# A change to a kernel

A Trainium2 kernel in raw Bass. Each change is traced through the code before it is run; then its result is given, and at the end why.

## The inputs

From the reference program:

~~~python
kernel_name = 'mk_decoder_postln_d1_seqx_r4_54f300'
~~~

The reference program's inputs, by name, type and shape:

~~~text
x: float32 [1, 2048, 256]
ctx_1024: float32 [1, 1601, 256]
L0_attn_wq: float32 [256, 256]
L0_attn_bq: float32 [256]
L0_attn_wk: float32 [256, 256]
L0_attn_bk: float32 [256]
L0_attn_wv: float32 [256, 256]
L0_attn_bv: float32 [256]
L0_attn_wo: float32 [256, 256]
L0_attn_bo: float32 [256]
L0_xattn_learnable_matrix: float32 [256, 256]
L0_ffn_shared_w1: float32 [1024, 256]
L0_ffn_shared_w2: float32 [256, 1024]
L0_ffn_experts_w1: float32 [8, 1024, 256]
L0_ffn_experts_w2: float32 [8, 256, 1024]
L0_ffn_gate_w: float32 [8, 256]
~~~

## The kernel

This version passes the check below. Parts that the changes do not touch are left out, as marked.

~~~python
import numpy as np
import concourse.bass as bass
from concourse import mybir
from contextlib import ExitStack
S = 2048
D = 256
H = 16
DH = D // H
CTX = 1601
HID = 1024
NE = 8
P = 128
DC = D // P
NT = S // P
QB = 512
NQ = S // QB
TPQ = QB // P
HC = HID // P
CT = (CTX + P - 1) // P
CLAST = CTX - (CT - 1) * P
EPS = 1e-5
NEG = -1.0e30
WSCALE = 256.0
SLOTS = 4
MROW = 96
ZROW = SLOTS * DH
NSTACK = 4
QUADS = [(qb, 4 * k) for qb in range(NQ) for k in range(qb + 1)]
NQUAD = len(QUADS)
PIECES = [(t, c, min(QB, (t + 1) * P - c)) for t in range(NT) for c in range(0, (t + 1) * P, QB)]
NPIECE = len(PIECES)
PIECES_OF_QUAD = [5, 5, 5, 5, 4, 4, 4, 4, 4, 0]
assert sum(PIECES_OF_QUAD) == NPIECE and len(PIECES_OF_QUAD) == NQUAD
VW = 32
def decoder_layer(nc, x, xT, ctx_n, ctxT, wq, wk, wv, wo, b_qk, bv, bo, lm, w1T, w2T, gT, out):
    f32, f16, bf16, u32 = mybir.dt.float32, mybir.dt.float16, mybir.dt.bfloat16, mybir.dt.uint32
    ALU = mybir.AluOpType
    ACT = mybir.ActivationFunctionType
    X = mybir.AxisListType.X
    q_split = nc.dram_tensor("q_split", (2, D, S), f16).ap()
    k_split = nc.dram_tensor("k_split", (2, D, S), f16).ap()
    whole = ExitStack()
    with whole:
        def keep(name, shape, dt):
            return whole.enter_context(nc.sbuf_tensor(name, shape, dt))
# ... lines 46 to 52 left out
        attn = keep("attn", [P, NT, DH + D], f32)
        with ExitStack() as two:
            values = two.enter_context(nc.sbuf_tensor("values", [P, H, NT, VW], f32))
            qstack = two.enter_context(nc.sbuf_tensor("qstack", [P, NSTACK, S], f16))
            kstack = two.enter_context(nc.sbuf_tensor("kstack", [P, NSTACK, S], f16))
            project(nc, f32, f16, ALU, ACT, x, xT, ctx_n, ctxT, wq, wk, wv, wo, b_qk, bv, bo, lm, gT,
                    q_split, k_split, res, wo_split, xm, gate_split, bo_rows, ident32, eps_col,
                    attn, values, qstack, kstack)
            attend(nc, f32, f16, bf16, ALU, ACT, X, q_split, k_split, ident32, attn, values, qstack, kstack)
        with ExitStack() as three:
            x2T = three.enter_context(nc.sbuf_tensor("x2T", [P, 2, DC, S], f16))
            gates = three.enter_context(nc.sbuf_tensor("gates", [P, NT, NE + 1], f32))
            mix(nc, f32, f16, u32, ALU, ACT, res, attn, wo_split, xm, gate_split, bo_rows, ident32,
                eps_col, x2T, gates)
            feed_forward(nc, f32, f16, ALU, ACT, res, x2T, gates, eps_col, w1T, w2T, out)
def project(nc, f32, f16, ALU, ACT, x, xT, ctx_n, ctxT, wq, wk, wv, wo, b_qk, bv, bo, lm, gT,
            q_split, k_split, res, wo_split, xm, gate_split, bo_rows, ident32, eps_col,
            attn, values, qstack, kstack):
    es = ExitStack()
    with es:
        def sb(name, shape, dt):
            return es.enter_context(nc.sbuf_tensor(name, shape, dt))
        def sem(name):
            return es.enter_context(nc.semaphore(name))
# ... lines 77 to 90 left out
        proj = [es.enter_context(nc.psum_tensor(f"proj{i}", [P, QB], f32)) for i in range(2)]
        vps = [es.enter_context(nc.psum_tensor(f"vps{i}", [P, D], f32)) for i in range(2)]
        tps = [es.enter_context(nc.psum_tensor(f"tps{i}", [P, D], f32)) for i in range(2)]
        mps = es.enter_context(nc.psum_tensor("mps", [P, DC, D], f32))
# ... lines 95 to 104 left out
        def _(sp):
            for c in range(DC):
                sp.dma_start(xT_sb[:, c, :], xT[c * P:(c + 1) * P, :]).then_inc(xT_in, 16)
            for n, w in enumerate((wq, wk, wv, wo)):
                sp.dma_start(w_in[:, n], w.rearrange("(c p) n -> p c n", p=P)).then_inc(w_loaded, 16)
            sp.dma_start(res[:], x.rearrange("(t p) d -> p t d", p=P)).then_inc(res_in, 16)
            for q in range(NQ):
                for n in range(4):
                    sp.wait_ge(qk_lo, 4 * q + n + 1)
                    what, c = n // 2, n % 2
                    for half in range(2):
                        sp.dma_start((q_split, k_split)[what][half, c * P:(c + 1) * P, q * QB:(q + 1) * QB],
                                     qk16[:, n, half, :]).then_inc(qk_stored[n], 16)
            sp.wait_ge(res_in, 16)
            for n in range(4):
                sp.wait_ge(qk_stored[n], 16 * 2 * NQ)
        @block.scalar
        def _(act):
            nc.scalar.dma_start(b_cols[:], b_qk).then_inc(small_in, 16)
            nc.scalar.dma_start(g_in[:], gT.rearrange("(c p) n -> p c n", p=P)).then_inc(small_in, 16)
            nc.scalar.dma_start(bo_rows[:], bo.partition_broadcast(P)).then_inc(small_in, 16)
            nc.scalar.dma_start(bv_rows[:], bv.partition_broadcast(P)).then_inc(small_in, 16)
            for c in range(DC):
                nc.scalar.dma_start(ctxT_sb[:, c, :], ctxT[c * P:(c + 1) * P, :]).then_inc(ctx_in, 16)
            nc.scalar.dma_start(lm_sb[:], lm.rearrange("(c p) n -> p c n", p=P)).then_inc(ctx_in, 16)
            nc.scalar.dma_start(ctx_sb[:, 0:CT - 1, :], ctx_n[0:(CT - 1) * P, :].rearrange("(t p) d -> p t d", p=P)).then_inc(ctx_in, 16)
            nc.scalar.dma_start(ctx_sb[0:CLAST, CT - 1, :], ctx_n[(CT - 1) * P:CTX, :]).then_inc(ctx_in, 16)
            act.wait_ge(small_in, 16 * 4)
            nc.scalar.activation(bq_scaled[:], b_cols[:, 0], ACT.Copy, scale=0.25).then_inc(bias_scaled, 1)
            act.wait_ge(bias_scaled, 1)
            for g in range(4 * NQ):
                what, c = (g % 4) // 2, g % 2
                act.wait_ge(qk_ready, g + 1)
                if g >= 2:
                    act.wait_ge(qk_lo, g - 1)
                nc.scalar.activation(qk32[:, g % 2], proj[g % 2][:], ACT.Identity,
                                     bias=bq_scaled[:, c:c + 1] if what == 0 else b_cols[:, 1, c:c + 1],
                                     scale=DH ** -0.5 if what == 0 else 1.0).then_inc(qk_copied, 1)
            for t in range(CT):
                n = P if t < CT - 1 else CLAST
                act.wait_ge(t_ready, t + 1)
                nc.scalar.activation(t_act[0:n, t], tps[t % 2][0:n], ACT.Gelu).then_inc(t_done, 1)
        @block.gpsimd
        def _(pool):
            nc.gpsimd.memset(ident32[:], 0.0).then_inc(pool_zeroed, 1)
            nc.gpsimd.memset(eps_col[:], EPS).then_inc(pool_done, 1)
            nc.gpsimd.memset(values[:, :, :, DH:VW], 0.0).then_inc(pool_zeroed, 1)
            pool.wait_ge(pool_zeroed, 2)
            nc.gpsimd.affine_select(out=ident32[:], in_=ident32[:], compare_op=ALU.not_equal, fill=1.0,
                                    base=0, pattern=[[-1, P]], channel_multiplier=1).then_inc(pool_done, 1)
            nc.gpsimd.memset(values[:, :, :, DH:DH + 1], 1.0).then_inc(pool_done, 1)
            pool.wait_ge(pool_done, 3)
        @block.vector
        def _(dve):
            def split(hi, lo, whole_, n):
                nc.vector.tensor_copy(hi, whole_).then_inc(hi_done, 1)
                dve.wait_ge(hi_done, n)
                nc.vector.tensor_tensor(lo, whole_, hi, ALU.subtract).then_inc(split_done, 1)
            nc.vector.memset(kstack[ZROW:P], 0.0).then_inc(stacks_set, 1)
            nc.vector.memset(qstack[ZROW:P], 0.0).then_inc(stacks_set, 1)
            dve.wait_ge(stacks_set, 1)
            nc.vector.memset(kstack[MROW:MROW + 1], 1.0).then_inc(stacks_set, 1)
            dve.wait_ge(w_loaded, 16 * 4)
            for n in range(2):
                split(w_split[:, n, 0], w_split[:, n, 1], w_in[:, n], n + 1)
            dve.wait_ge(xT_in, 16 * DC)
            for q in range(NQ):
                cols = slice(q * QB, (q + 1) * QB)
                split(x_split[:, 0, :, cols], x_split[:, 1, :, cols], xT_sb[:, :, cols], 3 + q)
            split(w_split[:, 2, 0], w_split[:, 2, 1], w_in[:, 2], 3 + NQ)
            split(wo_split[:, 0], wo_split[:, 1], w_in[:, 3], 4 + NQ)
            dve.wait_ge(small_in, 16 * 4)
            split(gate_split[:, 0], gate_split[:, 1], g_in[:], 5 + NQ)
            for g in range(4 * NQ):
                dve.wait_ge(qk_copied, g + 1)
                if g >= 4:
                    dve.wait_ge(qk_stored[g % 4], 32 * (g // 4))
                nc.vector.tensor_copy(qk16[:, g % 4, 0], qk32[:, g % 2]).then_inc(qk_hi, 1)
                dve.wait_ge(qk_hi, g + 1)
                nc.vector.tensor_tensor(qk16[:, g % 4, 1], qk32[:, g % 2], qk16[:, g % 4, 0],
                                        ALU.subtract).then_inc(qk_lo, 1)
            for t in range(NT):
                dve.wait_ge(v_ready, t + 1)
                nc.vector.tensor_tensor(values[:, :, t, 0:DH], vps[t % 2][:].rearrange("p (h d) -> p h d", d=DH),
                                        bv_rows[:].rearrange("p (h d) -> p h d", d=DH), ALU.add).then_inc(v_done, 1)
            dve.wait_ge(m_ready, 1)
            nc.vector.tensor_copy(xm[:], mps[:]).then_inc(m_copied, 1)
        @block.tensor
        def _(pe):
            products = [(0, 0), (0, 1), (1, 0)]
            for g in range(4 * NQ):
                q, what, c = g // 4, (g % 4) // 2, g % 2
                pe.wait_ge(split_done, 3 + q)
                if g >= 2:
                    pe.wait_ge(qk_copied, g - 1)
                n = 0
                for k in range(DC):
                    for a, b in products:
                        mm = nc.tensor.matmul(proj[g % 2][:], w_split[:, what, a, k, c * P:(c + 1) * P],
                                              x_split[:, b, k, q * QB:(q + 1) * QB], start=(n == 0), stop=(n == 5))
                        n += 1
                mm.then_inc(qk_ready, 1)
            pe.wait_ge(split_done, 3 + NQ)
            for t in range(NT):
                if t >= 2:
                    pe.wait_ge(v_done, t - 1)
                n = 0
                for k in range(DC):
                    for a, b in products:
                        mm = nc.tensor.matmul(vps[t % 2][:], x_split[:, a, k, t * P:(t + 1) * P],
                                              w_split[:, 2, b, k], start=(n == 0), stop=(n == 5))
                        n += 1
                mm.then_inc(v_ready, 1)
            pe.wait_ge(ctx_in, 16 * 5)
            for t in range(CT):
                n = P if t < CT - 1 else CLAST
                if t >= 2:
                    pe.wait_ge(t_done, t - 1)
                for k in range(DC):
                    mm = nc.tensor.matmul(tps[t % 2][0:n], ctxT_sb[:, k, t * P:t * P + n], lm_sb[:, k],
                                          start=(k == 0), stop=(k == DC - 1))
                mm.then_inc(t_ready, 1)
            for c in range(DC):
                for t in range(CT):
                    n = P if t < CT - 1 else CLAST
                    pe.wait_ge(t_done, t + 1)
                    mm = nc.tensor.matmul(mps[:, c], t_act[0:n, t, c * P:(c + 1) * P], ctx_sb[0:n, t],
                                          start=(t == 0), stop=(t == CT - 1))
            mm.then_inc(m_ready, 1)
def attend(nc, f32, f16, bf16, ALU, ACT, X, q_split, k_split, ident32, attn, values, qstack, kstack):
    es = ExitStack()
    with es:
        def sb(name, shape, dt):
            return es.enter_context(nc.sbuf_tensor(name, shape, dt))
        def sem(name):
            return es.enter_context(nc.semaphore(name))
        ident16 = sb("ident16", [P, P], bf16)
        hide_keys = sb("hide_keys", [P, P], bf16)
        hide_queries = sb("hide_queries", [P, P], bf16)
        zeros16 = sb("zeros16", [P, P], bf16)
        ones16 = sb("ones16", [P, QB], bf16)
        fold = sb("fold", [P, VW], f32)
        probs = sb("probs", [P, 2, TPQ * QB], f32)
# ... lines 248 to 253 left out
        scores = [es.enter_context(nc.psum_tensor(f"scores{i}", [P, 2 * QB], f32)) for i in range(2)]
        piece = [es.enter_context(nc.psum_tensor(f"piece{i}", [P, QB], f32)) for i in range(2)]
        acc = es.enter_context(nc.psum_tensor("acc", [P, QB], f32))
        misc = es.enter_context(nc.psum_tensor("misc", [P, QB], f32))
        folded = misc[:, 0:TPQ * VW].rearrange("p (t v) -> p t v", v=VW)
        maxT = misc[0:NT, 256:256 + P]
        const_zero, const_done = sem("const_zero"), sem("const_done")
        stack_in = [sem(f"stack_in{n}") for n in range(NSTACK)]
# ... lines 262 to 264 left out
        max_found, maxT_ready, max_row_ready = sem("max_found"), sem("maxT_ready"), sem("max_row_ready")
        v_ready, pv_done, acc_copied = sem("v_ready"), sem("pv_done"), sem("acc_copied")
        folded_ready, inv_ready, normed = sem("folded_ready"), sem("inv_ready"), sem("normed")
        half_width = []
        for qb, k0 in QUADS:
# ... lines 270 to 273 left out
        def _(sp):
            def load_stack(h, slot):
                for s in range(SLOTS):
                    for dst, src, half in ((qstack, q_split, s // 2), (kstack, k_split, s % 2)):
                        sp.dma_start(dst[s * DH:(s + 1) * DH, slot, :],
                                     src[half, bass.ds(h * DH, DH), :]).then_inc(stack_in[slot], 16)
            def load_max(slot, n):
                sp.wait_ge(max_row_ready, n)
                sp.dma_start(qstack[MROW:MROW + 1, slot, :], max_row[:, :]).then_inc(max_in, 16)
            for h in range(NSTACK):
                load_stack(h, h)
            load_max(0, 1)
            def turn(i, last):
                for j in range(NSTACK):
                    if not (last and j == NSTACK - 1):
                        load_max((j + 1) % NSTACK, i + j + 2)
                    if not last:
                        sp.wait_ge(scores_ready, i * (2 * NQUAD) + 2 * NQUAD * (j + 1))
                        load_stack(i + (j + NSTACK), j)
            with sp.Fori(0, H // NSTACK - 1) as k:
                turn(k * NSTACK, False)
            turn(H - NSTACK, True)
        @block.gpsimd
        def _(pool):
            nc.gpsimd.memset(ident16[:], 0.0).then_inc(const_zero, 1)
            nc.gpsimd.memset(hide_keys[:], 0.0).then_inc(const_zero, 1)
            nc.gpsimd.memset(hide_queries[:], 0.0).then_inc(const_zero, 1)
            nc.gpsimd.memset(zeros16[:], 0.0).then_inc(const_done, 1)
            nc.gpsimd.memset(ones16[:], 1.0).then_inc(const_done, 1)
            nc.gpsimd.memset(fold[:], 0.0).then_inc(const_zero, 1)
            nc.gpsimd.memset(v_head[:, 1], 1.0).then_inc(const_done, 1)
            nc.gpsimd.memset(partial[:], NEG * 10.0).then_inc(const_done, 1)
            pool.wait_ge(const_zero, 4)
            nc.gpsimd.affine_select(out=ident16[:], in_=ident16[:], compare_op=ALU.not_equal, fill=1.0,
                                    base=0, pattern=[[-1, P]], channel_multiplier=1).then_inc(const_done, 1)
            nc.gpsimd.affine_select(out=hide_keys[:], in_=hide_keys[:], compare_op=ALU.is_ge, fill=NEG,
                                    base=0, pattern=[[-1, P]], channel_multiplier=1).then_inc(const_done, 1)
            nc.gpsimd.affine_select(out=hide_queries[:], in_=hide_queries[:], compare_op=ALU.is_ge, fill=NEG,
                                    base=0, pattern=[[1, P]], channel_multiplier=-1).then_inc(const_done, 1)
            for r in range(P // VW):
                pool.wait_ge(const_zero, 4 + r)
                nc.gpsimd.affine_select(out=fold[:], in_=fold[:], compare_op=ALU.not_equal, fill=1.0,
                                        base=-VW * r, pattern=[[-1, VW]], channel_multiplier=1).then_inc(const_zero, 1)
            pool.wait_ge(const_zero, 4 + P // VW)
            def copy_values(h, n, slot, first):
                if not first:
                    pool.wait_ge(pv_done, n * NQUAD - NQUAD + 1)
                nc.gpsimd.tensor_copy(v_head[:, slot], values[:, bass.ds(h, 1)].rearrange("p o t v -> p (o t) v")).then_inc(v_ready, 1)
            copy_values(0, 0, 0, True)
            copy_values(1, 1, 1, False)
            with pool.Fori(1, H // 2) as k:
                for j in range(2):
                    copy_values(k * 2 + j, k * 2 + j, j, False)
        @block.scalar
        def _(act):
            act.wait_ge(const_done, 7)
            for half in range(2):
                for j in range(2):
                    at = (2 * half + j) * QB
                    fill = nc.scalar.activation(probs[:, 1, at:at + QB], ones16[:], ACT.Copy)
                fill.then_inc(exp_done, 1)
            def head(h, last):
                for s, (qb, k0) in enumerate(QUADS):
                    for half in range(2):
                        w = sum(half_width[s][half])
                        act.wait_ge(scores_ready, h * (2 * NQUAD) + (2 * s + half + 1))
                        if half == 0:
                            act.wait_ge(pv_done, h * NQUAD + s)
                        nc.scalar.activation(probs[:, s % 2, half * 2 * QB:half * 2 * QB + w],
                                             scores[half][:, 0:w], ACT.Exp).then_inc(exp_done, 1)
                    for b in range(NQ):
                        if b < NQ - 1 and s == LAST_QUAD[b] + 1:
                            act.wait_ge(pv_done, h * NQUAD + LAST_QUAD[b] + 2)
                            act.wait_ge(folded_ready, h * NQ + b)
                            nc.scalar.activation(acc_sb[:, b % 2], acc[:], ACT.Copy).then_inc(acc_copied, 1)
                    if s == 0:
                        act.wait_ge(pv_done, h * NQUAD + 1)
                        act.wait_ge(folded_ready, h * NQ)
                        nc.scalar.activation(acc_sb[:, (NQ - 1) % 2], acc[:], ACT.Copy).then_inc(acc_copied, 1)
            with act.Fori(0, H) as h:
                head(h, False)
            act.wait_ge(pv_done, H * NQUAD + 1)
            act.wait_ge(folded_ready, H * NQ)
            nc.scalar.activation(acc_sb[:, (NQ - 1) % 2], acc[:], ACT.Copy).then_inc(acc_copied, 1)
        @block.tensor
        def _(pe):
            pe.wait_ge(const_done, 7)
            pe.wait_ge(const_zero, 4 + P // VW)
            def form_piece(h, slot, n):
                t, c, w = PIECES[n]
                bank = piece[n % 2]
                if not (isinstance(h, int) and h == 0 and n < 2):
                    pe.wait_ge(piece_done, h * NPIECE + (n - 1))
                diagonal = c + w == (t + 1) * P
                mm = nc.tensor.matmul(bank[:, 0:w], qstack[0:MROW, slot, t * P:(t + 1) * P],
                                      kstack[0:MROW, slot, c:c + w], start=True, stop=not diagonal)
                if diagonal:
                    mm = nc.tensor.matmul(bank[:, w - P:w], ident16[:], hide_keys[:], start=False, stop=True)
                mm.then_inc(piece_ready, 1)
            pe.wait_ge(stack_in[0], STACK_DMAS)
            for n in range(NPIECE):
                form_piece(0, 0, n)
            pe.wait_ge(max_found, 1)
            nc.tensor.transpose(maxT, neg_max[:], ident32[:]).then_inc(maxT_ready, 1)
            def scores_half(h, slot, s, half):
                qb, k0 = QUADS[s]
                pe.wait_ge(exp_done, h * (2 * NQUAD) + (2 * s + half + 1))
                at = 0
                for j in (2 * half, 2 * half + 1):
                    w = half_width[s][half][j % 2]
                    kt = k0 + j
                    diagonal = k0 == qb * TPQ
                    mm = nc.tensor.matmul(scores[half][:, at:at + w], kstack[0:MROW + 1, slot, kt * P:(kt + 1) * P],
                                          qstack[0:MROW + 1, slot, (qb + 1) * QB - w:(qb + 1) * QB],
                                          start=True, stop=not diagonal)
                    if diagonal:
                        mm = nc.tensor.matmul(scores[half][:, at:at + P], ident16[:], hide_queries[:],
                                              start=False, stop=True)
                    at += w
                mm.then_inc(scores_ready, 1)
            def weigh(h, slot, s, exps):
                qb, k0 = QUADS[s]
                pe.wait_ge(exp_done, exps)
                first, last = k0 == 0, s == LAST_QUAD[qb]
                if first:
                    pe.wait_ge(acc_copied, h * NQ + (qb + 1))
                    pe.wait_ge(v_ready, h + 1)
                if qb == 0:
                    nc.tensor.matmul(acc[:], zeros16[:], ones16[:], start=True, stop=False)
                for j in range(TPQ):
                    w = half_width[s][j // 2][j % 2]
                    at = j // 2 * 2 * QB + (0 if j % 2 == 0 else half_width[s][j // 2][0])
                    mm = nc.tensor.matmul(acc[VW * j:VW * (j + 1), QB - w:QB], v_head[:, slot, k0 + j],
                                          probs[:, s % 2, at:at + w], start=first and qb > 0, stop=last)
                mm.then_inc(pv_done, 1)
            def fold_block(n, qb):
                pe.wait_ge(acc_copied, n)
                pe.wait_ge(normed, n - 1)
                for t in range(TPQ):
                    mm = nc.tensor.matmul(folded[:, t], acc_sb[:, qb % 2, t * P:(t + 1) * P], fold[:],
                                          start=True, stop=True)
                mm.then_inc(folded_ready, 1)
            nc.tensor.matmul(acc[:], zeros16[:], ones16[:], start=True, stop=False)
            def head(i, j, last):
                h = i + j
                slot, next_slot = j, (j + 1) % NSTACK
                piece_n = 0
                pe.wait_ge(max_in, h * 16 + 16)
                if not last:
                    pe.wait_ge(stack_in[next_slot], (i // NSTACK + 1 + (j + 1) // NSTACK) * STACK_DMAS
                               if isinstance(i, int) else i * (STACK_DMAS // NSTACK) + (1 + (j + 1) // NSTACK) * STACK_DMAS)
                for s in range(NQUAD):
                    todo = 0 if last else PIECES_OF_QUAD[s]
                    def some(m):
                        nonlocal piece_n, todo
                        for _ in range(min(m, todo)):
                            form_piece(h + 1, next_slot, piece_n)
                            piece_n += 1
                            todo -= 1
                    scores_half(h, slot, s, 0)
                    some(2)
                    scores_half(h, slot, s, 1)
                    some(2)
                    if s == NQUAD - 1 and not last:
                        pe.wait_ge(max_found, h + 2)
                        pe.wait_ge(normed, h * NQ + NQ)
                        nc.tensor.transpose(maxT, neg_max[:], ident32[:]).then_inc(maxT_ready, 1)
                    if s == 0:
                        weigh(None, (j + 1) % 2, NQUAD - 1, h * (2 * NQUAD) + 2)
                    else:
                        weigh(h, j % 2, s - 1, h * (2 * NQUAD) + (2 * s + 2))
                    some(5)
                    if s == 1:
                        fold_block(h * NQ + 1, NQ - 1)
                    for b in range(NQ - 1):
                        if s == LAST_QUAD[b] + 2:
                            fold_block(h * NQ + (b + 2), b)
            turns(pe, head)
            weigh(None, (H - 1) % 2, NQUAD - 1, H * 2 * NQUAD + 2)
            fold_block(H * NQ + 1, NQ - 1)
        @block.vector
        def _(dve):
            dve.wait_ge(const_done, 7)
            def reduce_piece(h, n):
                t, c, w = PIECES[n]
                dve.wait_ge(piece_ready, h * NPIECE + (n + 1))
                nc.vector.tensor_reduce(out=partial[:, t, c // QB:c // QB + 1], in_=piece[n % 2][:, 0:w],
                                        axis=X, op=ALU.max).then_inc(piece_done, 1)
            def find_max(h):
                dve.wait_ge(piece_done, h * NPIECE + NPIECE)
                nc.vector.tensor_reduce(out=neg_max[:], in_=partial[:], axis=X, op=ALU.max, negate=True).then_inc(max_found, 1)
            def copy_max(h, first):
                dve.wait_ge(maxT_ready, h + 1)
                if not first:
                    dve.wait_ge(max_in, h * 16)
                nc.vector.tensor_copy(max_row[:], maxT).then_inc(max_row_ready, 1)
            def norm_block(h, n, qb, pad):
                dve.wait_ge(folded_ready, n)
                nc.vector.reciprocal(inv[:], folded[:, :, DH:DH + 1]).then_inc(inv_ready, 1)
                dve.wait_ge(inv_ready, n)
                nc.vector.tensor_tensor(attn[:, qb * TPQ:(qb + 1) * TPQ, bass.ds(h * DH + pad * DH, DH)],
                                        folded[:, :, 0:DH], inv[:].broadcast_to([P, TPQ, DH]), ALU.mult).then_inc(normed, 1)
            for n in range(NPIECE):
                reduce_piece(0, n)
            find_max(0)
            copy_max(0, True)
            def head(i, j, last):
                h = i + j
                piece_n = 0
                for s in range(NQUAD):
                    if not last:
                        for _ in range(PIECES_OF_QUAD[s]):
                            reduce_piece(h + 1, piece_n)
                            piece_n += 1
                    if s == NQUAD - 2 and not last:
                        find_max(h + 1)
                    for b in range(NQ - 1):
                        if s == LAST_QUAD[b] + 2:
                            norm_block(h, h * NQ + (b + 2), b, 1)
                    if s == 1:
                        norm_block(h, h * NQ + 1, NQ - 1, 0)
                    if s == NQUAD - 1 and not last:
                        copy_max(h + 1, False)
            turns(dve, head)
            norm_block(H, H * NQ + 1, NQ - 1, 0)
LAST_QUAD = [max(s for s, (b, _) in enumerate(QUADS) if b == qb) for qb in range(NQ)]
STACK_DMAS = 16 * 2 * SLOTS
def turns(engine, head):
    with engine.Fori(0, H // NSTACK - 1) as k:
        for j in range(NSTACK):
            head(k * NSTACK, j, False)
    for j in range(NSTACK):
        head(H - NSTACK, j, j == NSTACK - 1)
def mix(nc, f32, f16, u32, ALU, ACT, res, attn, wo_split, xm, gate_split, bo_rows, ident32,
        eps_col, x2T, gates):
    es = ExitStack()
    with es:
        def sb(name, shape, dt):
            return es.enter_context(nc.sbuf_tensor(name, shape, dt))
        def sem(name):
            return es.enter_context(nc.semaphore(name))
        yT = sb("yT", [P, 2, 2, DC, QB], f16)
        yT32 = sb("yT32", [P, 2, DC, QB], f32)
        summed = sb("summed", [P, 2, TPQ, D], f32)
        stats = sb("stats", [P, 2, TPQ, 6], f32)
        mean_var = sb("mean_var", [P, 2, TPQ, 2], f32)
        sd = sb("sd", [P, 2, TPQ], f32)
# ... lines 521 to 531 left out
        tps = [es.enter_context(nc.psum_tensor(f"turned{i}", [P, DC, QB], f32)) for i in range(2)]
        ops = [es.enter_context(nc.psum_tensor(f"ops{i}", [P, TPQ, D], f32)) for i in range(2)]
# ... lines 534 to 537 left out
        NI = 3 * NQ
        NM = 2 * NQ
        block = es.enter_context(nc.Block())
        def halves(n):
            if n < NM:
                return yT[:, n % 2]
            g = n - NM
            return x2T[:, :, :, g * QB:(g + 1) * QB]
        def los(n):
            return n + 1 if n < NQ else n + 1 - NQ
        @block.tensor
        def _(pe):
            def wait_read(n):
                pe.wait_ge(hi_done, n + 1)
                if n // NQ != 1:
                    pe.wait_ge(lo_done, los(n))
            def turn(n):
                step, g = divmod(n, NQ)
                if n >= 2:
                    wait_read(n - 2)
                if step:
                    pe.wait_ge(ln_done, (n - NQ + 1))
                for c in range(DC):
                    for t in range(TPQ):
                        tile = g * TPQ + t
                        src = attn[:, tile, DH + c * P:DH + (c + 1) * P] if step == 0 else res[:, tile, c * P:(c + 1) * P]
                        mm = nc.tensor.transpose(tps[n % 2][:, c, t * P:(t + 1) * P], src, ident32[:])
                mm.then_inc(turned, 1)
            def multiply(n):
                step = n // NQ
                w = (wo_split, xm, gate_split)[step]
                width = D if step < 2 else NE
                wait_read(n)
                if n >= 2:
                    pe.wait_ge(added, n - 1)
                for t in range(TPQ):
                    if step == 1:
                        for k in range(DC):
                            mm = nc.tensor.matmul(ops[n % 2][:, t], yT32[:, n % 2, k, t * P:(t + 1) * P], w[:, k],
                                                  start=(k == 0), stop=(k == DC - 1))
                        continue
                    m = 0
                    for k in range(DC):
                        for a, b in ((0, 0), (0, 1), (1, 0)):
                            mm = nc.tensor.matmul(ops[n % 2][:, t, 0:width], halves(n)[:, a, k, t * P:(t + 1) * P],
                                                  w[:, b, k], start=(m == 0), stop=(m == 5))
                            m += 1
                mm.then_inc(product, 1)
            turn(0)
            for n in range(NI):
                if n + 1 < NI:
                    turn(n + 1)
                multiply(n)
        @block.scalar
        def _(act):
            def hi(n):
                act.wait_ge(turned, n + 1)
                if 2 <= n < NM:
                    act.wait_ge(product, n - 1)
                nc.scalar.activation(yT32[:, n % 2] if n // NQ == 1 else halves(n)[:, 0], tps[n % 2][:],
                                     ACT.Copy).then_inc(hi_done, 1)
            hi(0)
            for n in range(NI):
                if n + 1 < NI:
                    hi(n + 1)
                if n < NM:
                    act.wait_ge(aggr_done, TPQ * (n + 1))
                    if n >= 2:
                        act.wait_ge(rstd_done, n - 1)
                    nc.scalar.activation(sd[:, n % 2], mean_var[:, n % 2, :, 1], ACT.Sqrt, bias=eps_col[:]).then_inc(sd_done, 1)
            act.wait_ge(vstep, 1)
            nc.scalar.activation(gap_exp[:], gap[:], ACT.Exp).then_inc(exp_done, 1)
        @block.gpsimd
        def _(pool):
            for g in range(NQ):
                nc.gpsimd.tensor_tensor(res[:, g * TPQ:(g + 1) * TPQ], res[:, g * TPQ:(g + 1) * TPQ],
                                        bo_rows[:].rearrange("p (o d) -> p o d", o=1).broadcast_to([P, TPQ, D]), ALU.add).then_inc(biased, 1)
            nc.gpsimd.iota(experts[:], pattern=[[0, 1], [1, NE]], base=0, channel_multiplier=0,
                           allow_small_or_imprecise_dtypes=True).then_inc(experts_ready, 1)
            for n in range(NM):
                pool.wait_ge(rstd_done, n + 1)
                pool.wait_ge(added, n + 1)
                g = n % NQ
                for t in range(TPQ):
                    ln = nc.gpsimd.tensor_scalar(res[:, g * TPQ + t], summed[:, n % 2, t], mean_var[:, n % 2, t, 0:1],
                                                 rstd[:, n % 2, t:t + 1], ALU.subtract, ALU.mult)
                ln.then_inc(ln_done, 1)
        @block.vector
        def _(dve):
            def lo(n):
                if n // NQ == 1:
                    return
                dve.wait_ge(hi_done, n + 1)
                nc.vector.tensor_tensor(halves(n)[:, 1], tps[n % 2][:], halves(n)[:, 0], ALU.subtract).then_inc(lo_done, 1)
            lo(0)
            for n in range(NI):
                if n + 1 < NI:
                    lo(n + 1)
                step, g = divmod(n, NQ)
                tiles = slice(g * TPQ, (g + 1) * TPQ)
                dve.wait_ge(product, n + 1)
                if step == 2:
                    nc.vector.tensor_copy(logits[:, tiles], ops[n % 2][:, :, 0:NE]).then_inc(added, 1)
                    continue
                if step == 0:
                    dve.wait_ge(biased, g + 1)
                else:
                    dve.wait_ge(ln_done, n - NQ + 1)
                if n >= 2:
                    dve.wait_ge(ln_done, n - 1)
                nc.vector.tensor_tensor(summed[:, n % 2], ops[n % 2][:], res[:, tiles], ALU.add).then_inc(added, 1)
                dve.wait_ge(added, n + 1)
                if n >= 2:
                    dve.wait_ge(sd_done, n - 1)
                for t in range(TPQ):
                    nc.vector.bn_stats(stats[:, n % 2, t], summed[:, n % 2, t]).then_inc(stats_done, 1)
                for t in range(TPQ):
                    dve.wait_ge(stats_done, n * TPQ + t + 1)
                    nc.vector.bn_aggr(mean_var[:, n % 2, t], stats[:, n % 2, t]).then_inc(aggr_done, 1)
                dve.wait_ge(sd_done, n + 1)
                nc.vector.reciprocal(rstd[:, n % 2], sd[:, n % 2]).then_inc(rstd_done, 1)
            dve.wait_ge(added, NI)
            for t in range(NT):
                nc.vector.max(top[:, t], logits[:, t]).then_inc(top_done, 1)
            for t in range(NT):
                dve.wait_ge(top_done, t + 1)
                nc.vector.max_index(top_at[:, t], top[:, t], logits[:, t]).then_inc(top_done, 1)
            nc.vector.tensor_tensor(gap[:], top[:, :, 1:2], top[:, :, 0:1], ALU.subtract).then_inc(vstep, 1)
            dve.wait_ge(top_done, 2 * NT)
            nc.vector.tensor_copy(at32[:], top_at[:, :, 0:2]).then_inc(vstep, 1)
            dve.wait_ge(exp_done, 1)
            nc.vector.tensor_scalar(den[:], gap_exp[:], 1.0, WSCALE, ALU.add, ALU.mult).then_inc(vstep, 1)
            dve.wait_ge(vstep, 3)
            nc.vector.reciprocal(pair[:, :, 0:1], den[:]).then_inc(vstep, 1)
            dve.wait_ge(vstep, 4)
            nc.vector.tensor_tensor(pair[:, :, 1:2], pair[:, :, 0:1], gap_exp[:], ALU.mult).then_inc(vstep, 1)
            dve.wait_ge(experts_ready, 1)
            for r in range(2):
                nc.vector.tensor_tensor(hot[:, r], experts[:].broadcast_to([P, NT, NE]),
                                        at32[:, :, r:r + 1].broadcast_to([P, NT, NE]), ALU.is_equal).then_inc(vstep, 1)
            dve.wait_ge(vstep, 7)
            for r in range(2):
                nc.vector.tensor_tensor(hot[:, r], hot[:, r], pair[:, :, r:r + 1].broadcast_to([P, NT, NE]),
                                        ALU.mult).then_inc(vstep, 1)
            nc.vector.memset(gates[:, :, NE:NE + 1], 1.0 / WSCALE).then_inc(vstep, 1)
            dve.wait_ge(vstep, 10)
            nc.vector.tensor_tensor(gates[:, :, 0:NE], hot[:, 0], hot[:, 1], ALU.add).then_inc(vstep, 1)
def feed_forward(nc, f32, f16, ALU, ACT, res, x2T, gates, eps_col, w1T, w2T, out):
    es = ExitStack()
    with es:
        def sb(name, shape, dt):
            return es.enter_context(nc.sbuf_tensor(name, shape, dt))
        def sem(name):
            return es.enter_context(nc.semaphore(name))
        NX = NE + 1
# ... lines 693 to 697 left out
        hid = sb("hid", [P, 2, 2, HC, QB], f16)
        stats = sb("f_stats", [P, NT, 6], f32)
        mean_var = sb("f_mean_var", [P, NT, 2], f32)
        sd = sb("f_sd", [P, NT], f32)
        rstd = sb("f_rstd", [P, NT], f32)
        final = sb("final", [P, NT, D], f32)
        hps = [es.enter_context(nc.psum_tensor(f"hps{i}", [P, QB], f32)) for i in range(2)]
        yps = [es.enter_context(nc.psum_tensor(f"yps{i}", [P, TPQ, D], f32)) for i in range(2)]
        w1_loaded, w2_loaded, w_hi, w_lo = sem("w1_loaded"), sem("w2_loaded"), sem("w_hi"), sem("w_lo")
        h_ready, silu_done, hid_hi, hid_lo = sem("h_ready"), sem("silu_done"), sem("hid_hi"), sem("hid_lo")
        y_ready, y_added = sem("y_ready"), sem("y_added")
        stats_done, aggr_done, sd_done, rstd_done, final_done, stored = (
            sem("f_stats_done"), sem("f_aggr_done"), sem("f_sd_done"), sem("f_rstd_done"), sem("final_done"), sem("stored"))
        block = es.enter_context(nc.Block())
        def per_expert(engine, body):
            with engine.Fori(0, NE // 2) as k:
                for j in range(2):
                    body(k * 2, j, False)
            body(NE, 0, True)
        @block.sync
        def _(sp):
            def load(e):
                sp.dma_start(w1_in[:], w1T[bass.ds(e, 1)].rearrange("o (c p) h -> p (o c) h", p=P)).then_inc(w1_loaded, 16)
                sp.dma_start(w2_in[:], w2T[bass.ds(e, 1)].rearrange("o (c p) d -> p (o c) d", p=P)).then_inc(w2_loaded, 16)
            load(0)
            with sp.Fori(1, NX) as e:
                sp.wait_ge(w_lo, e * 2)
                load(e)
            for b in range(NQ):
                sp.wait_ge(final_done, TPQ * (b + 1))
                sp.dma_start(out[b * QB:(b + 1) * QB, :].rearrange("(t p) d -> p t d", p=P),
                             final[:, b * TPQ:(b + 1) * TPQ]).then_inc(stored, 16)
            sp.wait_ge(stored, 16 * NQ)
        @block.gpsimd
        def _(pool):
            for e in range(NX):
                slot = e % 2
                if e >= 2:
                    pool.wait_ge(y_ready, e * NQ - NQ)
                pool.wait_ge(w1_loaded, e * 16 + 16)
                nc.gpsimd.tensor_scalar(w1[:, slot, 0], w1_in[:], WSCALE, None, ALU.mult).then_inc(w_hi, 1)
                pool.wait_ge(w2_loaded, e * 16 + 16)
                nc.gpsimd.tensor_scalar(w2[:, slot, 0], w2_in[:], WSCALE, None, ALU.mult).then_inc(w_hi, 1)
        @block.scalar
        def _(act):
            def activate(n, b):
                for j in range(HC):
                    act.wait_ge(h_ready, n * HC + (j + 1))
                    if not (isinstance(n, int) and n == 0 and j < 2):
                        act.wait_ge(hid_lo, n * HC + (j - 1))
                    nc.scalar.activation(hid32[:, j % 2], hps[j % 2][:], ACT.Silu, scale=1.0 / WSCALE).then_inc(silu_done, 1)
                    if j == 0 and not (isinstance(n, int) and n < 2):
                        act.wait_ge(y_ready, n - 1)
                    act.wait_ge(silu_done, n * HC + (j + 1))
                    nc.scalar.activation(hid[:, b % 2, 0, j], hid32[:, j % 2], ACT.Copy).then_inc(hid_hi, 1)
            activate(0, 0)
            def expert(i, j, last):
                for b in range(NQ):
                    if not (last and b == NQ - 1):
                        activate(i * NQ + (j * NQ + b + 1), b + 1)
            per_expert(act, expert)
            for b in range(NQ):
                act.wait_ge(aggr_done, TPQ * (b + 1))
                nc.scalar.activation(sd[:, b * TPQ:(b + 1) * TPQ], mean_var[:, b * TPQ:(b + 1) * TPQ, 1], ACT.Sqrt,
                                     bias=eps_col[:]).then_inc(sd_done, 1)
        @block.tensor
        def _(pe):
            def widen(e, slot, n, b):
                if b == 0:
                    pe.wait_ge(w_hi, e * 2 + 2)
                    pe.wait_ge(w_lo, e * 2 + 2)
                for j in range(HC):
                    if not (isinstance(n, int) and n == 0 and j < 2):
                        pe.wait_ge(silu_done, n * HC + (j - 1))
                    m = 0
                    for k in range(DC):
                        for a, c in ((0, 0), (0, 1), (1, 0)):
                            mm = nc.tensor.matmul(hps[j % 2][:], w1[:, slot, a, k, j * P:(j + 1) * P],
                                                  x2T[:, c, k, b * QB:(b + 1) * QB], start=(m == 0), stop=(m == 5))
                            m += 1
                    mm.then_inc(h_ready, 1)
            def narrow(slot, n, b):
                pe.wait_ge(hid_hi, n * HC + HC)
                pe.wait_ge(hid_lo, n * HC + HC)
                for t in range(TPQ):
                    m = 0
                    for j in range(HC):
                        for a, c in ((0, 0), (0, 1), (1, 0)):
                            mm = nc.tensor.matmul(yps[b % 2][:, t], hid[:, b % 2, a, j, t * P:(t + 1) * P],
                                                  w2[:, slot, c, j], start=(m == 0), stop=(m == 3 * HC - 1))
                            m += 1
                mm.then_inc(y_ready, 1)
            widen(0, 0, 0, 0)
            def expert(i, j, last):
                for b in range(NQ):
                    n = i * NQ + (j * NQ + b)
                    if b < NQ - 1:
                        widen(i + j, j, n + 1, b + 1)
                    elif not last:
                        widen(i + j + 1, 1 - j, n + 1, 0)
                    narrow(j, n, b)
            per_expert(pe, expert)
        @block.vector
        def _(dve):
            def weights(e, which, slot):
                dve.wait_ge(w_hi, e * 2 + (which + 1))
                src, dst = ((w1_in, w1), (w2_in, w2))[which]
                nc.vector.scalar_tensor_tensor(out=dst[:, slot, 1], in0=src[:], scalar=WSCALE, in1=dst[:, slot, 0],
                                               op0=ALU.mult, op1=ALU.subtract).then_inc(w_lo, 1)
            def second_halves(n, b):
                for j in range(HC):
                    dve.wait_ge(hid_hi, n * HC + (j + 1))
                    nc.vector.tensor_tensor(hid[:, b % 2, 1, j], hid32[:, j % 2], hid[:, b % 2, 0, j], ALU.subtract).then_inc(hid_lo, 1)
            weights(0, 0, 0)
            weights(0, 1, 0)
            second_halves(0, 0)
            def expert(i, j, last):
                for b in range(NQ):
                    n = i * NQ + (j * NQ + b)
                    if not (last and b == NQ - 1):
                        second_halves(n + 1, b + 1)
                    dve.wait_ge(y_ready, n + 1)
                    if not (isinstance(n, int) and n < NQ):
                        dve.wait_ge(y_added, n * TPQ)
                    for t in range(TPQ):
                        tile = b * TPQ + t
                        nc.vector.scalar_tensor_tensor(out=res[:, tile], in0=yps[b % 2][:, t],
                                                       scalar=gates[:, tile, NE:NE + 1] if last else gates[:, tile, bass.ds(i + j, 1)],
                                                       in1=res[:, tile], op0=ALU.mult, op1=ALU.add).then_inc(y_added, 1)
                    if b < 2 and not last:
                        weights(i + j + 1, b, 1 - j)
            per_expert(dve, expert)
            for t in range(NT):
                dve.wait_ge(y_added, NX * NQ * TPQ - NT + t + 1)
                nc.vector.bn_stats(stats[:, t], res[:, t]).then_inc(stats_done, 1)
            for t in range(NT):
                dve.wait_ge(stats_done, t + 1)
                nc.vector.bn_aggr(mean_var[:, t], stats[:, t]).then_inc(aggr_done, 1)
            for b in range(NQ):
                tiles = slice(b * TPQ, (b + 1) * TPQ)
                dve.wait_ge(sd_done, b + 1)
                nc.vector.reciprocal(rstd[:, tiles], sd[:, tiles]).then_inc(rstd_done, 1)
                dve.wait_ge(rstd_done, b + 1)
                for t in range(b * TPQ, (b + 1) * TPQ):
                    nc.vector.tensor_scalar(final[:, t], res[:, t], mean_var[:, t, 0:1], rstd[:, t:t + 1],
                                            ALU.subtract, ALU.mult).then_inc(final_done, 1)
def kernel(**inputs):
    import numpy as np
    import concourse.bacc as bacc
    from concourse import mybir
    from concourse.bass_utils import run_bass_kernel_spmd
    a = {k: np.asarray(v) for k, v in inputs.items()}
# ... lines 850 to 862 left out
    arrays = {k: np.ascontiguousarray(v) for k, v in arrays.items()}
    nc = bacc.Bacc("TRN2", target_bir_lowering=False, num_devices=1)
    args = {k: nc.dram_tensor(k, v.shape, mybir.dt.from_np(v.dtype), kind="ExternalInput").ap() for k, v in arrays.items()}
    out = nc.dram_tensor("out", (S, D), mybir.dt.float32, kind="ExternalOutput").ap()
# ... lines 867 to 870 left out
~~~

## The check

Each version is built for the chip and then run in the instruction-level simulator with its race detector on. The run must end, and the outputs must be finite and agree with the reference within bounds. A version can fail by a data race, a semaphore race, a deadlock, NaN or inf, wrong values, a read of memory that it has not written, or a refusal by the build. The simulator fills memory that was never written with NaN and refuses most reads of bytes that still belong to an earlier tile.

## Change 1, to the kernel above

~~~diff
--- before.py
+++ after.py
@@ -317,7 +317,7 @@
             pool.wait_ge(const_zero, 4 + P // VW)
             def copy_values(h, n, slot, first):
                 if not first:
-                    pool.wait_ge(pv_done, n * NQUAD - NQUAD + 1)
+                    pool.wait_ge(pv_done, n * NQUAD - (NQUAD - 2))
                 nc.gpsimd.tensor_copy(v_head[:, slot], values[:, bass.ds(h, 1)].rearrange("p o t v -> p (o t) v")).then_inc(v_ready, 1)
             copy_values(0, 0, 0, True)
             copy_values(1, 1, 1, False)
@@ -338,22 +338,22 @@
                         w = sum(half_width[s][half])
                         act.wait_ge(scores_ready, h * (2 * NQUAD) + (2 * s + half + 1))
                         if half == 0:
-                            act.wait_ge(pv_done, h * NQUAD + s)
+                            act.wait_ge(pv_done, h * NQUAD + (s + 1))
                         nc.scalar.activation(probs[:, s % 2, half * 2 * QB:half * 2 * QB + w],
                                              scores[half][:, 0:w], ACT.Exp).then_inc(exp_done, 1)
                     for b in range(NQ):
                         if b < NQ - 1 and s == LAST_QUAD[b] + 1:
-                            act.wait_ge(pv_done, h * NQUAD + LAST_QUAD[b] + 2)
-                            act.wait_ge(folded_ready, h * NQ + b)
+                            act.wait_ge(pv_done, h * NQUAD + (LAST_QUAD[b] + 3))
+                            act.wait_ge(folded_ready, h * NQ + (b + 1))
                             nc.scalar.activation(acc_sb[:, b % 2], acc[:], ACT.Copy).then_inc(acc_copied, 1)
                     if s == 0:
-                        act.wait_ge(pv_done, h * NQUAD + 1)
-                        act.wait_ge(folded_ready, h * NQ)
+                        act.wait_ge(pv_done, h * NQUAD + 2)
+                        act.wait_ge(folded_ready, h * NQ + 1)
                         nc.scalar.activation(acc_sb[:, (NQ - 1) % 2], acc[:], ACT.Copy).then_inc(acc_copied, 1)
             with act.Fori(0, H) as h:
                 head(h, False)
-            act.wait_ge(pv_done, H * NQUAD + 1)
-            act.wait_ge(folded_ready, H * NQ)
+            act.wait_ge(pv_done, H * NQUAD + 2)
+            act.wait_ge(folded_ready, H * NQ + 1)
             nc.scalar.activation(acc_sb[:, (NQ - 1) % 2], acc[:], ACT.Copy).then_inc(acc_copied, 1)
         @block.tensor
         def _(pe):
@@ -408,12 +408,13 @@
                 mm.then_inc(pv_done, 1)
             def fold_block(n, qb):
                 pe.wait_ge(acc_copied, n)
-                pe.wait_ge(normed, n - 1)
+                pe.wait_ge(normed, n)
                 for t in range(TPQ):
                     mm = nc.tensor.matmul(folded[:, t], acc_sb[:, qb % 2, t * P:(t + 1) * P], fold[:],
                                           start=True, stop=True)
                 mm.then_inc(folded_ready, 1)
-            nc.tensor.matmul(acc[:], zeros16[:], ones16[:], start=True, stop=False)
+            nc.tensor.matmul(acc[:], zeros16[:], ones16[:], start=True, stop=False).then_inc(pv_done, 1)
+            nc.tensor.matmul(misc[:, 0:P], zeros16[:], ident16[:], start=True, stop=True).then_inc(folded_ready, 1)
             def head(i, j, last):
                 h = i + j
                 slot, next_slot = j, (j + 1) % NSTACK
@@ -436,7 +437,7 @@
                     some(2)
                     if s == NQUAD - 1 and not last:
                         pe.wait_ge(max_found, h + 2)
-                        pe.wait_ge(normed, h * NQ + NQ)
+                        pe.wait_ge(normed, h * NQ + (NQ + 1))
                         nc.tensor.transpose(maxT, neg_max[:], ident32[:]).then_inc(maxT_ready, 1)
                     if s == 0:
                         weigh(None, (j + 1) % 2, NQUAD - 1, h * (2 * NQUAD) + 2)
@@ -454,6 +455,7 @@
         @block.vector
         def _(dve):
             dve.wait_ge(const_done, 7)
+            nc.vector.memset(attn[:, :, 0:DH], 0.0).then_inc(normed, 1)
             def reduce_piece(h, n):
                 t, c, w = PIECES[n]
                 dve.wait_ge(piece_ready, h * NPIECE + (n + 1))
@@ -468,7 +470,7 @@
                     dve.wait_ge(max_in, h * 16)
                 nc.vector.tensor_copy(max_row[:], maxT).then_inc(max_row_ready, 1)
             def norm_block(h, n, qb, pad):
-                dve.wait_ge(folded_ready, n)
+                dve.wait_ge(folded_ready, n + 1)
                 nc.vector.reciprocal(inv[:], folded[:, :, DH:DH + 1]).then_inc(inv_ready, 1)
                 dve.wait_ge(inv_ready, n)
                 nc.vector.tensor_tensor(attn[:, qb * TPQ:(qb + 1) * TPQ, bass.ds(h * DH + pad * DH, DH)],
@@ -808,6 +810,7 @@
                 for j in range(HC):
                     dve.wait_ge(hid_hi, n * HC + (j + 1))
                     nc.vector.tensor_tensor(hid[:, b % 2, 1, j], hid32[:, j % 2], hid[:, b % 2, 0, j], ALU.subtract).then_inc(hid_lo, 1)
+            nc.vector.memset(stats[:, 0], 0.0).then_inc(y_added, 1)
             weights(0, 0, 0)
             weights(0, 1, 0)
             second_halves(0, 0)
@@ -817,8 +820,7 @@
                     if not (last and b == NQ - 1):
                         second_halves(n + 1, b + 1)
                     dve.wait_ge(y_ready, n + 1)
-                    if not (isinstance(n, int) and n < NQ):
-                        dve.wait_ge(y_added, n * TPQ)
+                    dve.wait_ge(y_added, n * TPQ + 1)
                     for t in range(TPQ):
                         tile = b * TPQ + t
                         nc.vector.scalar_tensor_tensor(out=res[:, tile], in0=yps[b % 2][:, t],
@@ -828,7 +830,7 @@
                         weights(i + j + 1, b, 1 - j)
             per_expert(dve, expert)
             for t in range(NT):
-                dve.wait_ge(y_added, NX * NQ * TPQ - NT + t + 1)
+                dve.wait_ge(y_added, NX * NQ * TPQ - NT + t + 2)
                 nc.vector.bn_stats(stats[:, t], res[:, t]).then_inc(stats_done, 1)
             for t in range(NT):
                 dve.wait_ge(stats_done, t + 1)
~~~

### Trace

1. Hunks in order.
- `copy_values`: `pv_done` wait goes from 10n−9 to 10n−8 (NQUAD = 10).
- ScalarE `head` and tail: every `pv_done` and `folded_ready` wait rises by 1.
- `fold_block`: `normed` wait goes from n−1 to n. The priming matmul into `acc` now increments `pv_done`; a new matmul writes `misc[:, 0:P]` and increments `folded_ready`.
- `head` on TensorE: `normed` wait before the `maxT` transpose rises by 1.
- VectorE in `attend`: new memset of `attn[:, :, 0:DH]` incrementing `normed`; `norm_block` waits `folded_ready` n+1.
- `feed_forward`: new memset of `stats[:, 0]` incrementing `y_added`; the `y_added` wait in `expert` becomes unconditional at 4n+1; the final wait rises by 1.

2. `pv_done`. Producers: the priming matmul (count 1), then each `weigh`. The Trainium skill, "TensorE: Matmul & The Clock Gate", states that matmuls start and end in program order, so weigh number m now gives m+1. Weighs: h=0, s=0 is the dummy one (count 2), s=1..9 give 3..11, h=1, s=0 gives 12; the tail weigh is number 161, count 162.
- Exp at h=0, s=0 waits for 1: met by priming, which needs only `const_done` 7 and `const_zero` 8 and lies after the first transpose. At s=2 it waits for 3, the weigh of quad 0, the last reader of `probs[:, 0]`. At h=15, s=9: 160, the weigh of quad 7 (number 159).
- Tail copy waits for 162, which is reached.
- `copy_values` n=1: 2, the dummy weigh, last reader of the primed `v_head[:, 1]`. n=2: 12, head 0's last quad. n=15: 142, number 141, head 13's last quad. With `n` a loop value the expression k*2*10−8 is 12 at k=1, positive.
All four waiting sites name the same weigh as before.

3. `folded_ready`. The new matmul gives 1, `fold_block(n)` gives n+1. Folds per head: LAST_QUAD = [0, 2, 5, 9], so s=1 (n=4h+1), s=2, s=4, s=7 (n=4h+2..4h+4).
- `acc_sb` copy at h=0, s=0 waits for 1, met by the new matmul. At s=1, b=0 also 1; slot 0 has no earlier reader. At s=3, b=1 it waits for 2, fold n=1, the reader of slot 1. At s=6, b=2: 3, fold n=2, reader of slot 0. h=1, s=0: 5, fold n=4, later than the slot 1 reader n=3.
- Tail waits for 65, fold n=64. `norm_block` final n=65 waits for 66, given by `fold_block(H * NQ + 1, ...)`.
The counts match their producers.

4. `normed`. The memset gives 1, norm number m gives m+1. Can a norm increment overtake the memset's? The first norm waits for `folded_ready` 2, from `fold_block(1)`, which has `pe.wait_ge(normed, 1)`; only the memset can meet that. `fold_block(2)` waits for 2, norm 1, the last reader of `folded`. The transpose at h waits for 4h+5, norm n=4h+4 issued at s=7; VectorE reaches it before `find_max` at s=8, with no dependence on s=9. The last fold waits for 65, norm 64, in head 15. No wait outruns its producer.

5. The `attn` memset. It covers columns 0:16 of all 16 tiles, fp32 in SBUF, legal on VectorE. The other writer is `norm_block(0, 1, 3, 0)`: tiles 12..15, `bass.ds(0, 16)`. Order: memset → `normed` 1 → fold 1 → `folded_ready` 2 → that write. `mix` reads only from `DH + c * P`. The printed lines of `project` do not write `attn`.

6. The new matmul into `misc[:, 0:P]`. Operands `zeros16` and `ident16` are bf16 [128,128], written by GpSimd; both count toward the seven `const_done` increments (four memsets, three selects), and `pe.wait_ge(const_done, 7)` needs all seven. Output is 128 fp32 columns in one bank: legal. It equals the bytes of `folded` (4 × 32 columns), whose folds all use `start=True`, so the cleared written-bits harm no open group.

7. Who else touches the `misc` bank at that moment? `misc` is [128, 512] fp32, 2048 bytes per partition, exactly one bank. `maxT` is `misc[0:NT, 256:256 + P]`, partitions 0..15, quadrant 0 of the same bank. TensorE order: transpose into `maxT` with `.then_inc(maxT_ready, 1)`, priming matmul into `acc`, new matmul into `misc[:, 0:P]`, with no wait between them. VectorE: `copy_max(0, True)` waits `maxT_ready` 1, then `tensor_copy(max_row[:], maxT)` reads that bank. The copy is released when the transpose completes; the new matmul, writing all four quadrants, runs just behind it. Does anything order the two? The matmul does not wait for `max_row_ready`; the first such link on TensorE is `pe.wait_ge(max_in, h * 16 + 16)` in `head`, after the matmul. The copy does not wait for `folded_ready`. The columns are disjoint (0:128 against 256:384), but the Trainium skill, "PSUM — Partial Sum Buffer", states that two engines on one bank and quadrant collide even at disjoint columns, and that PSUM is to be guarded by bank and quadrant rather than by address. A TensorE write and a VectorE read of one bank, quadrant 0, are therefore unordered.

8. Does the passing code contain the same unordered pair, which would show that address-disjoint access is tolerated? Folds against `copy_max`: `copy_max(0)` → `max_row_ready` → DMA → `max_in` 16 → `head(0)` → fold 1. Likewise `copy_max(h+1)` precedes head h+1's folds through `max_in`. Transpose against norm reads: guarded by the `normed` wait at s=9, whose only use is the shared bank, since `folded` and `maxT` share no bytes. `copy_max(h+1)` against fold at s=7: the transpose follows that fold on TensorE. Every earlier pair in this bank is ordered; the pair in step 7 is new.

9. `y_added`. The memset gives 1; add number m gives m+1. At n=0 the wait is 1, the memset alone; n=1 waits for 5, the four adds of n=0; n=35 waits for 141, the adds of n=34. `n` in `per_expert`'s loop is a loop value, so the removed condition was inactive there and formerly waited for 4n. Final loop: 144−16+t+2 = 130 at t=0, add number 129, tile 0 of the last expert; t=15 gives 145, the total. `bn_stats(stats[:, 0])` follows the memset through that wait. No other engine waits on `y_added` in the printed lines.

10. The `nc.Block()` line of `attend` and the allocations of `max_row`, `acc_sb` and `inv` are left out; nothing above rests on them.

11. Weighing. All shifted counts reach the same producers, no deadlock or ambiguous wait appears, and values are unchanged. The one fault is the matmul into `misc[:, 0:P]` against the first `copy_max` read of `maxT`: same bank, same quadrant, no semaphore edge on any schedule, and close in time. It is met early in `attend`. The remaining doubt is whether the detector judges PSUM by bank or by bytes; the check lists bank conflicts as races. The forecast is a data race by PSUM bank conflict.

Verdict before the run: it fails with a data race (chance of passing: 17 in 100).

### Result

The version failed with a data race.

~~~text
PsumBankConflict: PSUM bank conflict (core 0): DVE READ(misc) and the earlier PE WRITE(misc) both use PSUM bank 7, partitions 0-31, and nothing orders them: the earlier instruction is PE instruction #303 and engine DVE is only synchronized with PE instructions through #301.
Prior Instruction I-1186 :  PE Matmult out=[dt.float32@misc_set:[[512, 128], [1, 128]]] in=[dt.bfloat16@ident16_set:[[128, 128], [1, 128]], dt.bfloat16@zeros16_set:[[128, 128], [1, 128]]] start_tensor_calc=True stop_tensor_calc=True tile_size=(128, 128) tile_position=(0, 0)  update:S[folded_ready]++1
Current Instruction I-3842 : DVE TensorCopy wait:S[maxT_ready]>=1 out=[dt.float16@max_row_set:[[128, 16], [1, 128]]] in=[dt.float32@misc_set+256:[[512, 16], [1, 128]]]  update:S[max_row_ready]++1
~~~

## Trying a fix

Step 7 found it: #303 is the matmul into `misc[:, 0:P]` that change 1 added; DVE, through `maxT_ready`, is synchronized only to #301, the transpose. Placing that matmul before the transpose lets `maxT_ready` cover both writes and needs no new wait.

~~~diff
--- before.py
+++ after.py
@@ -374,4 +374,5 @@
             for n in range(NPIECE):
                 form_piece(0, 0, n)
+            nc.tensor.matmul(misc[:, 0:P], zeros16[:], ident16[:], start=True, stop=True).then_inc(folded_ready, 1)
             pe.wait_ge(max_found, 1)
             nc.tensor.transpose(maxT, neg_max[:], ident32[:]).then_inc(maxT_ready, 1)
@@ -415,5 +416,4 @@
                 mm.then_inc(folded_ready, 1)
             nc.tensor.matmul(acc[:], zeros16[:], ones16[:], start=True, stop=False).then_inc(pv_done, 1)
-            nc.tensor.matmul(misc[:, 0:P], zeros16[:], ident16[:], start=True, stop=True).then_inc(folded_ready, 1)
             def head(i, j, last):
                 h = i + j
~~~

The matmul now precedes the transpose in TensorE program order, so `maxT_ready` 1 puts `copy_max(0, True)` after both. Before that, VectorE reads only the `piece` banks. The operands are covered by `const_done` 7, and `folded_ready` still counts 1 before any fold. The transpose rewrites its own columns, so cleared written-bits do no harm. The remaining risk is a fault that the conflict hid, most likely in the shifted counts, which recount cleanly. Chance of passing: 92 in 100.

The patched version passed the check.

The run confirms that the moved matmul no longer conflicts with the first `copy_max` and that no second fault shows; the patched version was not run on a chip. The patch cures the fault: `maxT_ready` 1 now follows both TensorE writes. It adds no wait, gives up no part of the change, and leaves the `acc` priming matmul in place. The shifted counts passed together; no run tested a hunk alone.

## Why change 1 failed

The deciding rule stands in the Trainium skill, "PSUM — Partial Sum Buffer": two engines must not access one bank and 32-partition quadrant unordered, even at disjoint columns. Before the change no matmul wrote this bank between the first transpose and `copy_max(0, True)`, and the first fold came behind `max_in` 16, which that copy leads to.

A chip would be harmed whenever the two overlap (not run): the PSUM page reports a collision error and mostly wrong data for the reader, here the head 0 maxima.

The trace in hindsight. Step 7 decided it, and step 8 showed the pair was new. The result settles step 11's doubt: the detector reports the pair although its columns are disjoint.

Step 6 holds: `const_done` has seven increments, four memsets and three selects. Step 2 miscounts in "All four waiting sites": five lines wait on `pv_done`, one in `copy_values`, three in ScalarE's `head` and one in its tail. Step 11's "the check lists bank conflicts as races" is not in the printed check; only the result shows it.

Step 9's "No other engine waits on `y_added`" holds, as do the recounted values in steps 2 to 4 and 9. The patched version passes with all of those counts unchanged.

To carry over. When a change adds a matmul into a PSUM tensor whose other columns another engine reads or writes, list every access by another engine to that bank and quadrant, and find for each an order through semaphore waits and program order. A priming write placed after the instruction that releases the reader is not covered by that reader's wait.
